# A change to a kernel

A Trainium2 kernel in raw Bass. Each change is traced through the code before it is run; then its result is given, and at the end why.

## The inputs

From the reference program:

~~~python
kernel_name = 'mk_gnn_ffn_d1_gnn_r8_297c6f'
~~~

The reference program's inputs, by name, type and shape:

~~~text
x: float32 [12500, 256]
src: int32 [200000]
dst: int32 [200000]
edge_weight: float32 [200000]
L0_gnn_weight: float32 [256, 256]
L0_gnn_b: float32 [256]
L0_ffn_gamma: float32 [256]
L0_ffn_beta: float32 [256]
L0_ffn_Wr: float32 [256, 8]
L0_ffn_br: float32 [8]
L0_ffn_W1: float32 [8, 256, 512]
L0_ffn_b1: float32 [8, 512]
L0_ffn_W2: float32 [8, 512, 256]
L0_ffn_b2: float32 [8, 256]
~~~

## The kernel

This version passes the check below. Parts that the changes do not touch are left out, as marked.

~~~python
from contextlib import ExitStack
import concourse.bass as bass
from concourse import mybir
F32 = mybir.dt.float32
I32 = mybir.dt.int32
U32 = mybir.dt.uint32
BF16 = mybir.dt.bfloat16
F16 = mybir.dt.float16
ALU = mybir.AluOpType
ACT = mybir.ActivationFunctionType
AX_X = mybir.AxisListType.X
P = 128
NODES, D = 12500, 256
EDGES = 200000
EXPERTS, HID = 8, 512
EPS = 1e-5
NT = -(-NODES // P)
TAIL = NODES - (NT - 1) * P
KD, KH = D // P, HID // P
PER = 16
COLS = NT * PER
# ... lines 22 to 24 left out
BINS = NT + 1
GRP = 4
GRPS = PER // GRP
CHAINS = 2 * GRP
STEPS = -(-((EDGES + NT * (P - 1)) // P) // (2 * PER)) * 2
SLOTT = STEPS * PER
# ... lines 31 to 33 left out
EROWS = 2 * P
NE = (2 * NODES + EXPERTS * (EROWS - 1)) // EROWS
# ... lines 36 to 39 left out
LANES = 7
TURNS = NT // LANES
assert TURNS * LANES == NT and TURNS % 2 == 0
HL = 2 * D
WSCALE = 64.0
HUGE = 3.0e38
def done(steps, name, i):
    return i * len(steps) + steps.index(name) + 1
def rounds(eng, n, body):
    body(0)
    with eng.Fori(1, n - 1) as i:
        body(i)
    body(n - 1)
def is_first(i):
    return isinstance(i, int) and i == 0
def is_last(i, n):
    return isinstance(i, int) and i == n - 1
LN_DVE = ("stats", "aggr", "rstd", "norm")
# ... lines 58 to 67 stand in the diff
    edges_sorted = nc.dram_tensor("edges_sorted", (NSLOT, 4), I32).ap()
    x1_rows = nc.dram_tensor("x1_rows", (NT * P, D), F32).ap()
    xn_rows = nc.dram_tensor("xn_rows", (NT * P, HL), F16).ap()
    expert_in = nc.dram_tensor("expert_in", (NE * EROWS, HL), F16).ap()
    expert_out = nc.dram_tensor("expert_out", (NE * EROWS, D), F32).ap()
    with ExitStack() as ctx:
        def sb(name, shape, dt=F32):
            return ctx.enter_context(nc.sbuf_tensor(name, shape, dt))
        def sem(name):
            return ctx.enter_context(nc.semaphore(name))
        def sem2(name):
            return [sem(f"{name}{i}") for i in range(2)]
        acc = sb("acc", [P, NT, D])
        flat = acc[:, :, :].rearrange("p t d -> p (t d)")
        wsize = EXPERTS * KD * HID // 2
        w1h, w1l = (flat[:, k * wsize:(k + 1) * wsize].bitcast(F16)
                    .rearrange("p (e k n) -> p e k n", e=EXPERTS, k=KD) for k in range(2))
        w2h, w2l = (flat[:, k * wsize:(k + 1) * wsize].bitcast(F16)
                    .rearrange("p (e k n) -> p e k n", e=EXPERTS, k=KH) for k in range(2, 4))
        b2_sb = flat[:, 4 * wsize:4 * wsize + EXPERTS * D].rearrange("p (e n) -> p e n", e=EXPERTS)
        assert 4 * wsize + EXPERTS * D <= NT * D
        csize = 2 * LANES * D
        got1, got2, x1_in, summed = (flat[:, k * csize:(k + 1) * csize]
# ... lines 91 to 97 stand in the diff
        late = recs_f.rearrange("p t w -> p (t w)")
        y_rt, xn_rt, xnT_rt = (late[:, k * LANES * D:(k + 1) * LANES * D].rearrange("p (s n) -> p s n", s=LANES)
                               for k in range(3))
# ... lines 101 to 103 left out
        ex_xT = late[:, 0:4 * EROWS].bitcast(F16).rearrange("p (s n) -> p s n", s=2)
        ex_hh, ex_hl = (late[:, 4 * EROWS * (1 + k):4 * EROWS * (2 + k)].bitcast(F16)
# ... lines 106 to 108 left out
        ramp = sb("ramp", [P, SLOTT])
        past = sb("past", [P, SLOTT], BF16)
        zeros = sb("zeros", [P, ZROWS * D])
        tri = sb("tri", [P, P], BF16)
        rest = sb("rest", [P, P], BF16)
        ones = sb("ones", [P, P], BF16)
        onesf = sb("onesf", [P, P])
        ident = sb("ident", [P, P])
        ident16 = sb("ident16", [P, P], F16)
        valid = sb("valid", [P, 1])
        eps = sb("eps", [P, 1])
        gw_sb = sb("gw_sb", [P, KD, D])
        gb_sb = sb("gb_sb", [P, D])
        gamma_sb = sb("gamma_sb", [P, D])
# ... lines 123 to 130 stand in the diff
        pairs_in = rows_flat[:, 0:2 * LANES * D].bitcast(F16).rearrange("p (b s n) -> p b s n", b=2, s=LANES)
        ex_h = rows_flat[:, 0:8 * EROWS].rearrange("p (s n) -> p s n", s=2)
        ex_y = rows_flat[:, 8 * EROWS:12 * EROWS].rearrange("p (s h n) -> p s h n", s=2, h=2)
        ex_x = rows_flat[:, 12 * EROWS:16 * EROWS].bitcast(F16).rearrange("p (s h n) -> p s h n", s=2, h=2)
        totals, base = (rows_flat[:, k * CHAINS * BINS:(k + 1) * CHAINS * BINS]
                        .rearrange("p (c b) -> p c b", c=CHAINS) for k in range(2))
        binsum = sb("binsum", [P, BINS])
        bintile_i = sb("bintile_i", [P, BINS], I32)
# ... lines 139 to 142 left out
        pos = sb("pos", [P, 2, PER])
# ... lines 144 to 149 left out
        stats = sb("stats", [P, 2, 6])
# ... lines 151 to 153 left out
        normed = sb("normed", [P, 2, D])
        normedT = sb("normedT", [P, 2, D])
        h_out = sb("h_out", [P, 2, D])
        rec_in = sb("rec_in", [P, 2, PER, 4], I32)
        rec_in_f = rec_in[:, :, :, :].bitcast(F32)
        pick = sb("pick", [P, 4, P])
# ... lines 160 to 165 stand in the diff
        picked = sb("picked", [P, NT])
        b1_rows = sb("b1_rows", [EXPERTS * KH, P])
        b1T = sb("b1T", [P, EXPERTS * KH])
# ... lines 169 to 177 left out
        tile_expert = sb("tile_expert", [1, NE], I32)
        dn = sb("dn", [P, NT])
        den = sb("den", [P, NT])
        slot_st = sb("slot_st", [P, 2, LANES, 2], I32)
        bank = [ctx.enter_context(nc.psum_tensor(f"bank{i}", [P, 512], F32)) for i in range(8)]
# ... lines 183 to 189 stand in the diff
        s_hot, s_hist = sem("s_hot"), sem("s_hist")
        s_mid, s_base, s_based, s_colT, s_ends, s_tbl = (sem(n) for n in (
            "s_mid", "s_base", "s_based", "s_colT", "s_ends", "s_tbl"))
        s_rank, s_read, s_count, s_red, s_pos = (sem(n) for n in (
            "s_rank", "s_read", "s_count", "s_red", "s_pos"))
        s_scat = sem2("s_scat")
        s_xin, s_ln_dve, s_ln_act, s_ln_pe, s_hst = (sem2(n) for n in (
            "s_xin", "s_ln_dve", "s_ln_act", "s_ln_pe", "s_hst"))
        s_recin = sem2("s_recin")
        s_row = [sem(f"s_row{k}") for k in range(PER)]
# ... lines 200 to 205 stand in the diff
        s_slots, s_etab = sem("s_slots"), sem("s_etab")
        s_pin, s_st_dve, s_disp = sem2("s_pin"), sem2("s_st_dve"), sem2("s_disp")
# ... lines 208 to 215 stand in the diff
            eng.wait_ge(s, value)
            eng.sem_inc(s_held[which], 1)
        def loads(eng, ap, top):
            return nc.values_load_multi_w_load_instructions(
                ap, engines=(eng.engine,), min_val=0, max_val=top, skip_runtime_bounds_check_because="a table of the program's own")[1]
        x_rows = x
        NP_ = NT // 2
# ... lines 223 to 225 left out
        def _(sp):
            def spread(ap, dst_sb, s):
                full = (P - 1) * COLS
                sp.dma_start(dst_sb[0:P - 1, :], ap[0:full].rearrange("(p t) -> p t", t=COLS)).then_inc(s, 16)
# ... lines 230 to 246 left out
            for k in range(NE * EROWS // (P * ZROWS)):
                sp.dma_start(zgrid[:, k * zn:(k + 1) * zn],
                             zeros[:, :].bitcast(F16)).then_inc(s_zeroed, 16)
            def node_tile(i):
                for sub in range(2):
                    t = 2 * i + sub
                    n = TAIL if is_last(i, NP_) and sub else P
                    if not is_first(i):
                        sp.wait_ge(s_ln_dve[sub], done(LN_DVE, "norm", i - 1))
                    sp.dma_start(xin[0:n, sub, :], x_rows[bass.ds(t * P, n), :]).then_inc(s_xin[sub], 16)
                for sub in range(2):
                    t = 2 * i + sub
                    sp.wait_ge(s_ln_act[sub], done(LN_ACT, "h", i))
                    sp.dma_start(h_rows[bass.ds(t * P, P), :], h_out[:, sub, :]).then_inc(s_hst[sub], 16)
            rounds(sp, NP_, node_tile)
            for sub in range(2):
                sp.wait_ge(s_scat[sub], 16 * PER * NP_)
            def sorted_step(i):
                for sub in range(2):
                    step = 2 * i + sub
                    if not is_first(i):
                        sp.wait_ge(s_sum, PER * (step - 1))
                    sp.dma_start(rec_in[:, sub, :, :],
                                 grid[:, bass.ds(step * PER, PER), :]).then_inc(s_recin[sub], 16)
            rounds(sp, STEPS // 2, sorted_step)
            x1_grid = x1_rows.rearrange("(t p) d -> p t d", p=P)
            xn_grid = xn_rows.rearrange("(t p) d -> p t d", p=P)
            sp.wait_ge(s_acc, SLOTT)
            for k in range(LANES):
# ... lines 276 to 282 stand in the diff
            def dispatch_turns(i):
                for b in range(2):
                    if not is_first(i):
                        sp.wait_ge(s_disp[b], 32 * LANES * i)
                    sp.dma_start(pairs_in[:, b], xn_grid[:, bass.ds(LANES * (2 * i + b), LANES), :])\
                        .then_inc(s_pin[b], 16)
            rounds(sp, TURNS // 2, dispatch_turns)
            for b in range(2):
                sp.wait_ge(s_disp[b], 32 * LANES * (TURNS // 2))
# ... lines 292 to 303 stand in the diff
                        .then_inc(s_exst[sub], 16)
            rounds(sp, NE // 2, expert_step)
            for sub in range(2):
                sp.wait_ge(s_exst[sub], 16 * (NE // 2))
            out_full = out[0:(NT - 1) * P, :].rearrange("(t p) d -> p t d", p=P)
            def combine_turns(i):
                for b in range(2):
                    if not is_first(i):
# ... lines 312 to 314 left out
                for b in range(2):
                    n = LANES - 1 if is_last(i, TURNS // 2) and b else LANES
                    sp.wait_ge(s_cdve[b], 2 * LANES * (i + 1))
                    sp.dma_start(out_full[:, bass.ds(LANES * (2 * i + b), n), :], summed[:, b, 0:n, :])\
                        .then_inc(s_out[b], 16)
            rounds(sp, TURNS // 2, combine_turns)
            sp.dma_start(out[(NT - 1) * P:NODES, :], summed[0:TAIL, 1, LANES - 1, :]).then_inc(s_out[1], 16)
            sp.wait_ge(s_out[0], 16 * (TURNS // 2))
            sp.wait_ge(s_out[1], 16 * (TURNS // 2) + 16)
        @block.gpsimd
# ... lines 325 to 330 stand in the diff
            g.memset(valid[:, :], 1.0).then_inc(s_const, 1)
            pool.wait_ge(s_const, 5)
            g.affine_select(out=tri[:, :], in_=tri[:, :], compare_op=ALU.is_gt, fill=0.0, base=0,
                            pattern=[[1, P]], channel_multiplier=-1).then_inc(s_const, 1)
            g.affine_select(out=rest[:, :], in_=rest[:, :], compare_op=ALU.is_ge, fill=0.0, base=0,
                            pattern=[[-1, P]], channel_multiplier=1).then_inc(s_const, 1)
            g.affine_select(out=ident[:, :], in_=ident[:, :], compare_op=ALU.not_equal, fill=1.0, base=0,
                            pattern=[[-1, P]], channel_multiplier=1).then_inc(s_const, 1)
            g.affine_select(out=valid[:, :], in_=valid[:, :], compare_op=ALU.is_ge, fill=0.0, base=TAIL - 1,
                            pattern=[[0, 1]], channel_multiplier=-1).then_inc(s_const, 1)
# ... lines 341 to 353 left out
            for sub in range(2):
                pool.wait_ge(s_hst[sub], 16 * NP_)
# ... lines 356 to 369 left out
            def dispatch_turns(i):
                for b in range(2):
                    held(pool, "pool", s_pin[b], 16 * (i + 1))
                    held(pool, "pool", s_st_dve[b], i + 1)
                    for k in range(LANES):
                        n = TAIL if is_last(i, TURNS // 2) and b and k == LANES - 1 else P
                        for c in range(2):
                            pool.indirect_dma_start(
# ... lines 378 to 380 left out
                                bounds_check=NE * EROWS - 1, oob_is_err=False).then_inc(s_disp[b], 16)
            rounds(pool, TURNS // 2, dispatch_turns)
            for sub in range(2):
                pool.wait_ge(s_exst[sub], 16 * (NE // 2))
            def fetch_turns(i):
                for b in range(2):
                    held(pool, "pool", s_cidx[b], i + 1)
                    for k in range(LANES):
                        n = TAIL if is_last(i, TURNS // 2) and b and k == LANES - 1 else P
                        for c, got in enumerate((got1, got2)):
                            pool.indirect_dma_start(
                                out=got[0:n, b, k, :], out_offset=None, in_=expert_out[:, :],
                                in_offset=bass.IndirectOffsetOnAxis(ap=slot_st[0:n, b, k, c:c + 1], axis=0),
                                bounds_check=NE * EROWS - 1, oob_is_err=False).then_inc(s_cg[b], 16)
            rounds(pool, TURNS // 2, fetch_turns)
        @block.tensor
        def _(pe):
# ... lines 398 to 414 stand in the diff
            for q in range(4):
# ... lines 416 to 428 stand in the diff
                for k in range(KD):
                    last = nc.tensor.transpose(bank[2 + sub][:, k * P:(k + 1) * P],
                                               normed[:, sub, k * P:(k + 1) * P], ident[:, :])
                last.then_inc(s_ln_pe[sub], 1)
            def ln_h(i, sub):
                pe.wait_ge(s_ln_act[sub], done(LN_ACT, "nT", i))
                for k in range(KD):
                    last = mm(bank[4 + sub][:, 0:D], normedT[:, sub, k * P:(k + 1) * P], gw_sb[:, k, :],
                              start=(k == 0), stop=(k == KD - 1))
                last.then_inc(s_ln_pe[sub], 1)
            pe.wait_ge(s_b1, 16)
            nc.tensor.transpose(bank[7][:, 0:EXPERTS * KH], b1_rows[:, :], ident[0:EXPERTS * KH, 0:EXPERTS * KH])\
                .then_inc(s_b1T, 1)
            pe.wait_ge(s_par, 16 * 6)
# ... lines 443 to 456 stand in the diff
                ln_T(i, 1)
                ln_h(i, 1)
            rounds(pe, NP_, sort_step)
            for sub in range(2):
                pe.wait_ge(s_ln_act[sub], done(LN_ACT, "h", NP_ - 1))
            def sum_step(i):
                for sub in range(2):
                    for k in range(PER):
# ... lines 465 to 472 left out
            def router_turn(i):
                pe.wait_ge(s_rt_dve, done(RT_DVE, "xn", i))
                for k in range(LANES):
                    if not is_first(i):
                        pe.wait_ge(s_rtT_act, LANES * i - LANES + k + 1)
                    for c in range(KD):
                        last = nc.tensor.transpose(bank[k][:, c * P:(c + 1) * P],
                                                   xn_rt[:, k, c * P:(c + 1) * P], ident[:, :])
                    last.then_inc(s_rtT_pe, 1)
                for k in range(LANES):
# ... lines 483 to 487 left out
                    for c in range(KD):
                        last = mm(bank[7][:, 0:EXPERTS], xnT_rt[:, k, c * P:(c + 1) * P], wr_sb[:, c, :],
                                  start=(c == 0), stop=(c == KD - 1))
                    last.then_inc(s_lg_pe, 1)
# ... lines 492 to 498 left out
            for q in range(2):
                last = mm(bank[2 + q][:, 0:half], ones[:, :], ch[:, q * half:(q + 1) * half], start=True, stop=True)
            last.then_inc(s_chp, 1)
            pe.wait_ge(s_ec, 1)
            mm(bank[6][0:EXPERTS, 0:1], eend[0:1, 0:EXPERTS], onesf[0:1, 0:1], start=True, stop=True).then_inc(s_ecs, 1)
            pe.wait_ge(s_etp, 1)
            mm(bank[7][0:1, 0:NE], ones[0:EXPERTS, 0:1], past[0:EXPERTS, 0:NE], start=True, stop=True).then_inc(s_ecs, 1)
            pe.wait_ge(s_wlow, 2 * EXPERTS)
            pe.wait_ge(s_etab, 1)
            def pairs_mm(dst_ap, left, right, first, last_one):
                for n, (a, b) in enumerate(((0, 0), (0, 1), (1, 0))):
# ... lines 510 to 517 stand in the diff
                    for h in range(2):
# ... lines 519 to 528 stand in the diff
                                 for t in (w1h, w1l)]
                            last = pairs_mm(bank[4 * sub + 1 + c // 2][:, c % 2 * EROWS:(c % 2 + 1) * EROWS],
# ... lines 531 to 536 stand in the diff
                        for c in range(KH):
                            at = c * EROWS + h * P
                            w = [t[:, bass.ds(exp[sub], 1), c, :].rearrange("p a n -> p (a n)")
                                 for t in (w2h, w2l)]
                            last = pairs_mm(bank[4 * sub + 3][:, h * D:(h + 1) * D],
                                            [ex_hh[:, sub, at:at + P], ex_hl[:, sub, at:at + P]], w,
                                            c == 0, c == KH - 1)
                    last.then_inc(s_ex_pe[sub], 1)
            rounds(pe, NE // 2, expert_step)
        @block.scalar
        def _(act):
            a = nc.scalar
            act.wait_ge(s_made, 7)
            def std_of(sub, s, wait_sem, value):
                act.wait_ge(wait_sem, value)
                a.activation(std[:, sub, :], mv[:, sub, 1:2], ACT.Sqrt, bias=eps[:, 0:1]).then_inc(s, 1)
            act.wait_ge(s_b1T, 1)
            a.copy(b1T[:, :], bank[7][:, 0:EXPERTS * KH]).then_inc(s_b1c, 1)
            def ln_tile(i):
                def take_T(sub):
                    act.wait_ge(s_ln_pe[sub], done(LN_PE, "nT", i))
                    a.copy(normedT[:, sub, :], bank[2 + sub][:, 0:D]).then_inc(s_ln_act[sub], 1)
                def take_h(sub):
                    if not is_first(i):
                        act.wait_ge(s_hst[sub], 16 * i)
                    act.wait_ge(s_ln_pe[sub], done(LN_PE, "h", i))
                    a.copy(h_out[:, sub, :], bank[4 + sub][:, 0:D]).then_inc(s_ln_act[sub], 1)
                std_of(0, s_ln_act[0], s_ln_dve[0], done(LN_DVE, "aggr", i))
                take_T(0)
                std_of(1, s_ln_act[1], s_ln_dve[1], done(LN_DVE, "aggr", i))
                take_h(0)
                take_T(1)
# ... lines 569 to 577 stand in the diff
                for k in range(LANES):
                    held(act, "act", s_lg_pe, LANES * i + k + 1)
                    a.copy(logits[:, bass.ds(LANES * i + k, 1), :].rearrange("p a e -> p (a e)"),
                           bank[7][:, 0:EXPERTS]).then_inc(s_lg_act, 1)
            rounds(act, TURNS, router_turn)
# ... lines 583 to 594 left out
            for e in range(EXPERTS):
                act.wait_ge(s_win[e % 2], 32 * (e // 2 + 1))
                for n, t in enumerate((w1h, w2h)):
                    a.activation(t[:, e].rearrange("p k n -> p (k n)"), w_in[:, e % 2, n, :], ACT.Copy,
                                 scale=WSCALE).then_inc(s_whigh, 1)
                if e + 2 < EXPERTS:
                    act.wait_ge(s_wlow, 2 * e + 2)
                    load_weights(e + 2)
# ... lines 603 to 613 stand in the diff
                        for c in range(2 * half, 2 * half + 2):
                            last = a.activation(ex_h[:, sub, c * EROWS:(c + 1) * EROWS],
                                                bank[4 * sub + 1 + half][:, c % 2 * EROWS:(c % 2 + 1) * EROWS],
# ... lines 617 to 622 stand in the diff
            v = nc.vector
            link_count = [0]
            def link(ins, s=s_mid):
                link_count[0] += 1
                ins.then_inc(s, 1)
                dve.wait_ge(s, link_count[0])
# ... lines 629 to 631 left out
            v.memset(ones[:, :], 1.0).then_inc(s_made, 1)
            v.memset(onesf[:, :], 1.0).then_inc(s_made, 1)
# ... lines 634 to 636 left out
            v.memset(fill_f[:, :, 1], 2.0 * P)
            v.memset(fill[:, :, 0], FAR).then_inc(s_zero, 1)
            dve.wait_ge(s_const, 1)
# ... lines 640 to 646 stand in the diff
            v.tensor_copy(recs[:, :, 0], dst_sb[:, :]).then_inc(s_recs, 1)
            v.tensor_copy(recs_f[:, :, 2], ew_sb[:, :]).then_inc(s_recs, 1)
            dve.wait_ge(s_recs, 4)
            link(v.tensor_scalar(em8[:, :], ramp[:, 0:EXPERTS], float(EXPERTS), None, ALU.subtract))
            dve.wait_ge(s_const, 9)
# ... lines 652 to 670 stand in the diff
            link(v.tensor_scalar(bintile_i[:, :], bintile_i[:, :], 7, None, ALU.arith_shift_right))
            link(v.tensor_copy(bintile[:, :], bintile_i[:, :]))
            link(v.tensor_tensor_scan(binend[:, :], onesf[:, 0:BINS], bintile[:, :], 0.0, ALU.mult, ALU.add))
            v.sem_inc(s_ends, 1)
            link(v.tensor_tensor(binsum[:, :], binend[:, :], bintile[:, :], ALU.subtract))
            link(v.tensor_scalar(base[:, 0, :], binsum[:, :], float(P), None, ALU.mult))
            for c in range(1, CHAINS):
                link(v.tensor_tensor(base[:, c, :], base[:, c - 1, :], totals[:, c - 1, :], ALU.add))
# ... lines 679 to 682 left out
            v.tensor_scalar(past[0:NT, :], ramp[0:NT, :], endcol[0:NT, 0:1], None, ALU.is_ge).then_inc(s_past, 1)
# ... lines 684 to 690 left out
            def positions(i, sub):
                t = 2 * i + sub
                dve.wait_ge(s_red, GRPS * t + GRPS)
                v.tensor_copy(pos_i[:, sub, :], pos[:, sub, :]).then_inc(s_pos, 1)
                dve.wait_ge(s_pos, done(POS, "int", t))
                v.tensor_scalar(pos_row[:, sub, :], pos_i[:, sub, :], P - 1, None, ALU.bitwise_and).then_inc(s_pos, 1)
                v.tensor_scalar(pos_col[:, sub, :], pos_i[:, sub, :], 7, None, ALU.arith_shift_right).then_inc(s_pos, 1)
                dve.wait_ge(s_pos, done(POS, "col", t))
                if not is_first(i):
                    dve.wait_ge(s_scat[sub], 16 * PER * i)
                v.scalar_tensor_tensor(out=addr[:, sub, :], in0=pos_row[:, sub, :], scalar=float(SLOTT),
                                       in1=pos_col[:, sub, :], op0=ALU.mult, op1=ALU.add).then_inc(s_pos, 1)
                v.tensor_copy(rec_out[:, sub, :, :], recs[:, bass.ds(PER * t, PER), :]).then_inc(s_pos, 1)
            def held_aggr(s, sub, value):
                held(dve, "dve", s, value)
                v.bn_aggr(mv[:, sub, :], stats[:, sub, :]).then_inc(s, 1)
            def sort_step(i):
# ... lines 708 to 735 stand in the diff
                    extract(3)
                    dve.wait_ge(s, done(LN_DVE, "rstd", i))
                    if not is_first(i):
                        dve.wait_ge(s_ln_pe[sub], done(LN_PE, "nT", i - 1))
                    v.tensor_scalar(normed[:, sub, :], xin[:, sub, :], mv[:, sub, 0:1], rstd[:, sub, 0:1],
                                    ALU.subtract, ALU.mult).then_inc(s, 1)
                    positions(i, sub)
            rounds(dve, NP_, sort_step)
            def make_pick(i, sub, k):
# ... lines 745 to 749 left out
                v.tensor_scalar(pick[:, k % 4, :], ramp[:, 0:P], rec_in_f[:, sub, k, 1:2],
                                rec_in_f[:, sub, k, 2:3], ALU.is_equal, ALU.mult).then_inc(s_pick, 1)
            def add_sum(i, sub, k, where):
# ... lines 753 to 757 left out
                v.tensor_tensor(place, place, bank[k % 4][:, 0:D], ALU.add).then_inc(s_acc, 1)
            def sum_step(i):
                for sub in range(2):
                    make_pick(i, sub, 0)
                    make_pick(i, sub, 1)
                    where = loads(dve, tile_bin[0:1, bass.ds(PER * (2 * i + sub), PER)], NT - 1)
                    for k in range(PER):
                        if k + 2 < PER:
                            make_pick(i, sub, k + 2)
                        add_sum(i, sub, k, where[k])
            dve.wait_ge(s_tbl, 8)
# ... lines 769 to 774 stand in the diff
                def lanes(name, one):
                    for k in range(LANES):
                        last = one(k)
# ... lines 778 to 812 stand in the diff
            numbers8 = em8[:, :].unsqueeze(1).broadcast_to([P, NT, EXPERTS])
            link(v.tensor_tensor(logits[:, :, :], logits[:, :, :],
                                 br_sb[:, :].unsqueeze(1).broadcast_to([P, NT, EXPERTS]), ALU.add))
            def largest(values, c, hot_c):
                link(v.tensor_reduce(vals[:, :, c], values, AX_X, ALU.max))
                link(v.tensor_tensor(hot_c, values, over_experts(vals[:, :, c]), ALU.is_equal))
                link(v.tensor_tensor(hot_c, hot_c, numbers8, ALU.mult))
# ... lines 820 to 825 left out
            v.tensor_tensor(dn[:, :], vals[:, :, 1], vals[:, :, 0], ALU.subtract).then_inc(s_exp, 1)
# ... lines 827 to 832 left out
            v.tensor_tensor(gate[:, :, 1], gate[:, :, 0], den[:, :], ALU.mult).then_inc(s_gate, 1)
# ... lines 834 to 873 left out
            for e in range(EXPERTS):
                for n, (high, low) in enumerate(((w1h, w1l), (w2h, w2l))):
                    dve.wait_ge(s_whigh, 2 * e + n + 1)
                    v.scalar_tensor_tensor(out=low[:, e].rearrange("p k n -> p (k n)"), in0=w_in[:, e % 2, n, :],
                                           scalar=WSCALE, in1=high[:, e].rearrange("p k n -> p (k n)"),
                                           op0=ALU.mult, op1=ALU.subtract).then_inc(s_wlow, 1)
# ... lines 880 to 888 left out
            def expert_step(i):
                exp = loads(dve, tile_expert[0:1, bass.ds(2 * i, 2)], EXPERTS - 1)
                for sub in range(2):
                    for half in range(2):
                        part = slice(half * 2 * EROWS, (half + 1) * 2 * EROWS)
                        dve.wait_ge(s_ex_act[sub], done(EX_ACT, ("gelu_a", "gelu_b")[half], i))
                        v.tensor_copy(ex_hh[:, sub, part], ex_h[:, sub, part]).then_inc(s_ex_dve[sub], 1)
                        dve.wait_ge(s_ex_dve[sub], done(EX_DVE, ("high_a", "high_b")[half], i))
                        v.tensor_tensor(ex_hl[:, sub, part], ex_h[:, sub, part], ex_hh[:, sub, part],
                                        ALU.subtract).then_inc(s_ex_dve[sub], 1)
                for sub in range(2):
                    if not is_first(i):
                        dve.wait_ge(s_exst[sub], 16 * i)
                    dve.wait_ge(s_ex_pe[sub], done(EX_PE, "down", i))
                    v.scalar_tensor_tensor(
                        out=ex_y[:, sub], in0=bank[4 * sub + 3][:, :].rearrange("p (h n) -> p h n", h=2),
                        scalar=1.0 / WSCALE, in1=b2_sb[:, bass.ds(exp[sub], 1), :].broadcast_to([P, 2, D]),
                        op0=ALU.mult, op1=ALU.add).then_inc(s_ex_dve[sub], 1)
            rounds(dve, NE // 2, expert_step)
            dve.wait_ge(s_gate, 1)
            for b in range(2):
                dve.wait_ge(s_disp[b], 32 * LANES * (TURNS // 2))
# ... lines 911 to 950 left out
~~~

## The check

Each version is built for the chip and then run in the instruction-level simulator with its race detector on. The run must end, and the outputs must be finite and agree with the reference within bounds. A version can fail by a data race, a semaphore race, a deadlock, NaN or inf, wrong values, a read of memory that it has not written, or a refusal by the build. The simulator fills memory that was never written with NaN and refuses most reads of bytes that still belong to an earlier tile.

## Change 1, to the kernel above

~~~diff
--- before.py
+++ after.py
@@ -58,10 +58,10 @@
 LN_ACT = ("std", "nT", "h")
 LN_PE = ("nT", "h")
 POS = ("int", "row", "col", "addr", "rec")
-RT_DVE = ("stats1", "aggr1", "rstd1", "y", "stats2", "aggr2", "rstd2", "scaled", "xn", "high", "low")
-RT_ACT = ("std1", "std2")
-EX_PE = ("xT", "up_a", "up_b", "down")
-EX_ACT = ("xT", "gelu_a", "gelu_b")
+RT_DVE = ("stats1", "aggr1", "rstd1", "shift1", "stats2", "aggr2", "scaled", "rstd2", "xn")
+RT_ACT = ("std1", "std2", "high")
+EX_PE = ("up_a", "up_b", "down")
+EX_ACT = ("gelu_a", "gelu_b")
 EX_DVE = ("high_a", "low_a", "high_b", "low_b", "y")
 def gnn_moe(nc, x, src, dst, edge_weight, gw, gb, gamma, beta, wr, br, w1, b1, w2, b2, out):
     h_rows = nc.dram_tensor("h_rows", (NT * P, D), F32).ap()
@@ -91,7 +91,7 @@
                                      .rearrange("p (b s n) -> p b s n", b=2, s=LANES) for k in range(4))
         recs = sb("recs", [P, COLS, 4], I32)
         recs_f = recs[:, :, :].bitcast(F32)
-        binf = recs_f[:, :, 3]
+        bins16 = sb("bins16", [P, COLS], BF16)
         src_sb, dst_sb = (flat[:, k * COLS:(k + 1) * COLS].bitcast(I32) for k in range(2))
         ew_sb = flat[:, 2 * COLS:3 * COLS]
         ramp_i = flat[:, 3 * COLS:3 * COLS + SLOTT].bitcast(I32)
@@ -123,8 +123,9 @@
         beta_sb = sb("beta_sb", [P, D])
         wr_sb = sb("wr_sb", [P, KD, EXPERTS])
         br_sb = sb("br_sb", [P, EXPERTS])
-        hot = sb("hot", [P, GRPS, GRP, BINS], BF16)
-        prod = sb("prod", [P, 2, GRP, BINS])
+        hot = sb("hot", [P, 2, BINS, PER], BF16)
+        numbers = sb("numbers", [P, BINS, PER], BF16)
+        prod = sb("prod", [P, 2, BINS, GRP])
         rows = sb("rows", [P, PER, D])
         rows_flat = rows[:, :, :].rearrange("p k d -> p (k d)")
         pairs_out = rows_flat[:, 0:LANES * D].bitcast(F16).rearrange("p (s n) -> p s n", s=LANES)
@@ -160,6 +161,7 @@
         stats_rt = sb("stats_rt", [P, LANES, 6])
         mv_rt = sb("mv_rt", [P, LANES, 2])
         std_rt = sb("std_rt", [P, LANES])
+        shift_rt = sb("shift_rt", [P, LANES])
         rstd_rt = sb("rstd_rt", [P, LANES])
         logits = sb("logits", [P, NT, EXPERTS])
         em8 = sb("em8", [P, EXPERTS])
@@ -183,7 +185,9 @@
         NG = GRP * BINS
         assert NG <= 512
         def counts(b):
-            return bank[b][:, 0:NG].rearrange("p (c b) -> p c b", c=GRP)
+            return bank[b][:, 0:NG].rearrange("p (b c) -> p b c", c=GRP)
+        def hot_of(sub, gidx):
+            return hot[:, sub, :, GRP * gidx:GRP * gidx + GRP]
         s_src, s_edge, s_par = sem("s_src"), sem("s_edge"), sem("s_par")
         s_const, s_made, s_recs = sem("s_const"), sem("s_made"), sem("s_recs")
         s_fill, s_zero, s_zeroed = sem("s_fill"), sem("s_zero"), sem("s_zeroed")
@@ -200,6 +204,7 @@
         s_pick, s_sum, s_acc = sem("s_pick"), sem("s_sum"), sem("s_acc")
         s_rt_dve, s_rt_act, s_rtT_pe, s_rtT_act, s_lg_pe, s_lg_act, s_x1st, s_xnst = (sem(n) for n in (
             "s_rt_dve", "s_rt_act", "s_rtT_pe", "s_rtT_act", "s_lg_pe", "s_lg_act", "s_x1st", "s_xnst"))
+        s_y, s_low = sem("s_y"), sem("s_low")
         s_b1, s_b1T, s_b1c, s_b2 = sem("s_b1"), sem("s_b1T"), sem("s_b1c"), sem("s_b2")
         s_ch, s_chp, s_m2, s_exp, s_ec, s_ecs, s_past, s_etp = (sem(n) for n in (
             "s_ch", "s_chp", "s_m2", "s_exp", "s_ec", "s_ecs", "s_past", "s_etp"))
@@ -208,8 +213,10 @@
         s_win, s_whigh, s_wlow = sem2("s_win"), sem("s_whigh"), sem("s_wlow")
         s_exin, s_ex_pe, s_ex_act, s_ex_dve, s_exst = (
             sem2("s_exin"), sem2("s_ex_pe"), sem2("s_ex_act"), sem2("s_ex_dve"), sem2("s_exst"))
+        s_exT_pe, s_exT_act = sem2("s_exT_pe"), sem2("s_exT_act")
         s_cx, s_cidx, s_cg, s_cdve, s_out = (sem2(n) for n in (
             "s_cx", "s_cidx", "s_cg", "s_cdve", "s_out"))
+        s_numbers = sem("s_numbers")
         s_gate, s_cleared = sem("s_gate"), sem("s_cleared")
         s_held = {n: sem(f"s_held_{n}") for n in ("pool", "act", "dve")}
         def held(eng, which, s, value):
@@ -276,7 +283,7 @@
                 sp.dma_start(x1_grid[:, k * TURNS:(k + 1) * TURNS, :],
                              acc[:, k * TURNS:(k + 1) * TURNS, :]).then_inc(s_x1st, 16)
             def router_turn(i):
-                sp.wait_ge(s_rt_dve, done(RT_DVE, "low", i))
+                sp.wait_ge(s_low, i + 1)
                 sp.dma_start(xn_grid[:, bass.ds(LANES * i, LANES), :], pairs_out).then_inc(s_xnst, 16)
             rounds(sp, TURNS, router_turn)
             sp.wait_ge(s_xnst, 16 * TURNS)
@@ -292,12 +299,15 @@
             sp.wait_ge(s_wlow, 2 * EXPERTS)
             in_grid = expert_in.rearrange("(t p) d -> p t d", p=P)
             out_grid = expert_out.rearrange("(t p) d -> p t d", p=P)
+            def load_rows(i, sub):
+                sp.dma_start(ex_x[:, sub], in_grid[:, bass.ds(2 * (2 * i + sub), 2), :]).then_inc(s_exin[sub], 16)
+            for sub in range(2):
+                load_rows(0, sub)
             def expert_step(i):
-                for sub in range(2):
-                    if not is_first(i):
-                        sp.wait_ge(s_ex_pe[sub], done(EX_PE, "xT", i - 1))
-                    sp.dma_start(ex_x[:, sub], in_grid[:, bass.ds(2 * (2 * i + sub), 2), :])\
-                        .then_inc(s_exin[sub], 16)
+                if not is_last(i, NE // 2):
+                    for sub in range(2):
+                        sp.wait_ge(s_exT_pe[sub], i + 1)
+                        load_rows(i + 1, sub)
                 for sub in range(2):
                     sp.wait_ge(s_ex_dve[sub], done(EX_DVE, "y", i))
                     sp.dma_start(out_grid[:, bass.ds(2 * (2 * i + sub), 2), :], ex_y[:, sub])\
@@ -325,6 +335,8 @@
         def _(pool):
             g = nc.gpsimd
             g.iota(ramp_i, [[1, SLOTT]], base=0, channel_multiplier=0).then_inc(s_const, 1)
+            g.iota(numbers[:, :, :], [[1, BINS], [0, PER]], base=0, channel_multiplier=0,
+                   allow_small_or_imprecise_dtypes=True).then_inc(s_numbers, 1)
             g.memset(tri[:, :], 1.0).then_inc(s_const, 1)
             g.memset(rest[:, :], 1.0).then_inc(s_const, 1)
             g.memset(ident[:, :], 0.0).then_inc(s_const, 1)
@@ -398,17 +410,20 @@
             mm = nc.tensor.matmul
             pe.wait_ge(s_made, 7)
             pe.wait_ge(s_const, 9)
-            def hist_step(t):
-                for gidx in range(GRPS):
-                    pe.wait_ge(s_hot, GRPS * t + gidx + 1)
-                    mm(counts(gidx % 2), ones[:, :], hot[:, gidx, :, :], start=is_first(t) and gidx < 2,
-                       stop=is_last(t, NT) and gidx >= GRPS - 2, skip_group_check=True).then_inc(s_hist, 1)
-            rounds(pe, NT, hist_step)
+            def hist_step(i):
+                for sub in range(2):
+                    pe.wait_ge(s_hot, 2 * i + sub + 1)
+                    for gidx in range(GRPS):
+                        last = mm(counts(gidx % 2), ones[:, :], hot_of(sub, gidx),
+                                  start=is_first(i) and sub == 0 and gidx < 2,
+                                  stop=is_last(i, NP_) and sub == 1 and gidx >= GRPS - 2, skip_group_check=True)
+                    last.then_inc(s_hist, 1)
+            rounds(pe, NP_, hist_step)
             pe.wait_ge(s_ends, 1)
             mm(bank[2][0:NT, 0:1], binend[0:1, 0:NT], onesf[0:1, 0:1], start=True, stop=True).then_inc(s_colT, 1)
             pe.wait_ge(s_base, 1)
             for b in range(2):
-                mm(counts(b), onesf[0:1, :], base[0:1, GRP * b:GRP * b + GRP, :], start=True, stop=False,
+                mm(counts(b), onesf[0:1, :], base[0:1, GRP * b:GRP * b + GRP, :].rearrange("p c b -> p b c"), start=True, stop=False,
                    skip_group_check=True).then_inc(s_based, 1)
             pe.wait_ge(s_past, 1)
             quarter = SLOTT // 4
@@ -416,13 +431,14 @@
                 mm(bank[3 + q][0:1, 0:quarter], ones[0:NT, 0:1], past[0:NT, q * quarter:(q + 1) * quarter],
                    start=True, stop=True).then_inc(s_tbl, 1)
             pe.wait_ge(s_tbl, 8)
-            def rank(t, gidx):
-                pe.wait_ge(s_hot, GRPS * NT + GRPS * t + gidx + 1)
-                mm(counts(gidx % 2), tri[:, :], hot[:, gidx, :, :], start=False, stop=False,
+            def rank(t, sub, gidx):
+                if gidx == 0:
+                    pe.wait_ge(s_hot, t + (NT + 1))
+                mm(counts(gidx % 2), tri[:, :], hot_of(sub, gidx), start=False, stop=False,
                    skip_group_check=True).then_inc(s_rank, 1)
-            def count(t, gidx):
+            def count(t, sub, gidx):
                 pe.wait_ge(s_read, GRPS * t + gidx + 1)
-                mm(counts(gidx % 2), rest[:, :], hot[:, gidx, :, :], start=False, stop=False,
+                mm(counts(gidx % 2), rest[:, :], hot_of(sub, gidx), start=False, stop=False,
                    skip_group_check=True).then_inc(s_count, 1)
             def ln_T(i, sub):
                 pe.wait_ge(s_ln_dve[sub], done(LN_DVE, "norm", i))
@@ -443,14 +459,14 @@
             def sort_step(i):
                 for sub in range(2):
                     t = 2 * i + sub
-                    rank(t, 0)
-                    rank(t, 1)
-                    count(t, 0)
-                    rank(t, 2)
-                    count(t, 1)
-                    rank(t, 3)
-                    count(t, 2)
-                    count(t, 3)
+                    rank(t, sub, 0)
+                    rank(t, sub, 1)
+                    count(t, sub, 0)
+                    rank(t, sub, 2)
+                    count(t, sub, 1)
+                    rank(t, sub, 3)
+                    count(t, sub, 2)
+                    count(t, sub, 3)
                     if sub == 0:
                         ln_T(i, 0)
                 ln_h(i, 0)
@@ -510,8 +526,7 @@
                     ins = mm(dst_ap, left[a], right[b], start=first and n == 0, stop=last_one and n == 2,
                              skip_group_check=True)
                 return ins
-            def expert_step(i):
-                exp = loads(pe, tile_expert[0:1, bass.ds(2 * i, 2)], EXPERTS - 1)
+            def turn_rows(i):
                 for sub in range(2):
                     bT = bank[4 * sub][:, :].bitcast(F16).rearrange("p (q h n) -> p q h n", q=4, h=2)
                     pe.wait_ge(s_exin[sub], 16 * (i + 1))
@@ -519,10 +534,13 @@
                         for q in range(4):
                             last = nc.tensor.transpose(bT[:, q, h, :], ex_x[:, sub, h, q * P:(q + 1) * P],
                                                        ident16[:, :])
-                    last.then_inc(s_ex_pe[sub], 1)
+                    last.then_inc(s_exT_pe[sub], 1)
+            turn_rows(0)
+            def expert_step(i):
+                exp = loads(pe, tile_expert[0:1, bass.ds(2 * i, 2)], EXPERTS - 1)
                 for sub in range(2):
                     xT = ex_xT[:, sub, :].rearrange("p (w k n) -> p w k n", w=2, k=KD)
-                    pe.wait_ge(s_ex_act[sub], done(EX_ACT, "xT", i))
+                    pe.wait_ge(s_exT_act[sub], i + 1)
                     for c in range(KH):
                         for k in range(KD):
                             w = [t[:, bass.ds(exp[sub], 1), k, c * P:(c + 1) * P].rearrange("p a n -> p (a n)")
@@ -531,6 +549,8 @@
                                             w, [xT[:, 0, k, :], xT[:, 1, k, :]], k == 0, k == KD - 1)
                         if c % 2:
                             last.then_inc(s_ex_pe[sub], 1)
+                if not is_last(i, NE // 2):
+                    turn_rows(i + 1)
                 for sub in range(2):
                     pe.wait_ge(s_ex_dve[sub], done(EX_DVE, "low_b", i))
                     for h in range(2):
@@ -569,9 +589,19 @@
                 take_h(1)
             rounds(act, NP_, ln_tile)
             def router_turn(i):
-                for n in range(2):
-                    act.wait_ge(s_rt_dve, done(RT_DVE, f"aggr{n + 1}", i))
+                def std_rt_of(name):
+                    act.wait_ge(s_rt_dve, done(RT_DVE, name, i))
                     a.activation(std_rt[:, :], mv_rt[:, :, 1], ACT.Sqrt, bias=eps[:, 0:1]).then_inc(s_rt_act, 1)
+                std_rt_of("aggr1")
+                held(act, "act", s_rt_dve, done(RT_DVE, "shift1", i))
+                for k in range(LANES):
+                    a.activation(y_rt[:, k, :], acc[:, bass.ds(LANES * i + k, 1), :].rearrange("p a d -> p (a d)"),
+                                 ACT.Identity, bias=shift_rt[:, k:k + 1], scale=rstd_rt[:, k:k + 1]).then_inc(s_y, 1)
+                std_rt_of("aggr2")
+                if not is_first(i):
+                    act.wait_ge(s_xnst, 16 * i)
+                act.wait_ge(s_rt_dve, done(RT_DVE, "xn", i))
+                a.copy(pairs_out[:, :, 0:D], xn_rt).then_inc(s_rt_act, 1)
                 for k in range(LANES):
                     act.wait_ge(s_rtT_pe, LANES * i + k + 1)
                     a.copy(xnT_rt[:, k, :], bank[k][:, 0:D]).then_inc(s_rtT_act, 1)
@@ -603,11 +633,13 @@
             act.wait_ge(s_etab, 1)
             act.wait_ge(s_wlow, 2 * EXPERTS)
             act.wait_ge(s_b1c, 1)
+            def take_xT(i):
+                for sub in range(2):
+                    act.wait_ge(s_exT_pe[sub], i + 1)
+                    a.copy(ex_xT[:, sub, :], bank[4 * sub][:, :].bitcast(F16)).then_inc(s_exT_act[sub], 1)
+            take_xT(0)
             def expert_step(i):
                 exp = loads(act, tile_expert[0:1, bass.ds(2 * i, 2)], EXPERTS - 1)
-                for sub in range(2):
-                    act.wait_ge(s_ex_pe[sub], done(EX_PE, "xT", i))
-                    a.copy(ex_xT[:, sub, :], bank[4 * sub][:, :].bitcast(F16)).then_inc(s_ex_act[sub], 1)
                 for sub in range(2):
                     for half in range(2):
                         held(act, "act", s_ex_pe[sub], done(EX_PE, ("up_a", "up_b")[half], i))
@@ -617,6 +649,8 @@
                                                 ACT.Gelu, bias=b1T[:, bass.ds(exp[sub] * KH + c, 1)],
                                                 scale=1.0 / WSCALE)
                         last.then_inc(s_ex_act[sub], 1)
+                if not is_last(i, NE // 2):
+                    take_xT(i + 1)
             rounds(act, NE // 2, expert_step)
         @block.vector
         def _(dve):
@@ -640,7 +674,7 @@
             link(v.tensor_copy(ramp[:, :], ramp_i))
             dve.wait_ge(s_src, 32)
             link(v.tensor_scalar(ramp_i[:, 0:COLS], src_sb[:, :], 7, None, ALU.arith_shift_right))
-            v.tensor_copy(binf, ramp_i[:, 0:COLS]).then_inc(s_recs, 1)
+            v.tensor_copy(bins16[:, :], ramp_i[:, 0:COLS]).then_inc(s_recs, 1)
             link(v.tensor_scalar(src_sb[:, :], src_sb[:, :], P - 1, None, ALU.bitwise_and))
             v.tensor_copy(recs_f[:, :, 1], src_sb[:, :]).then_inc(s_recs, 1)
             dve.wait_ge(s_edge, 64)
@@ -652,19 +686,19 @@
             link(v.tensor_copy(ident16[:, :], ident[:, :]))
             v.sem_inc(s_cleared, 1)
             dve.wait_ge(s_par, 16 * 6)
-            numbers = ramp[:, 0:BINS].unsqueeze(1).broadcast_to([P, GRP, BINS])
-            def one_hot(t, gidx):
-                cols = binf[:, bass.ds(PER * t + GRP * gidx, GRP)].unsqueeze(2).broadcast_to([P, GRP, BINS])
-                v.tensor_tensor(hot[:, gidx, :, :], numbers, cols, ALU.is_equal).then_inc(s_hot, 1)
-            def hist_step(t):
-                for gidx in range(GRPS):
-                    if not is_first(t):
-                        dve.wait_ge(s_hist, GRPS * t - GRPS + gidx + 1)
-                    one_hot(t, gidx)
-            rounds(dve, NT, hist_step)
-            dve.wait_ge(s_hist, GRPS * NT)
+            dve.wait_ge(s_numbers, 1)
+            def one_hot(t, sub):
+                cols = bins16[:, bass.ds(PER * t, PER)].unsqueeze(1).broadcast_to([P, BINS, PER])
+                v.tensor_tensor(hot[:, sub, :, :], numbers[:, :, :], cols, ALU.is_equal).then_inc(s_hot, 1)
+            def hist_step(i):
+                for sub in range(2):
+                    if not is_first(i):
+                        dve.wait_ge(s_hist, 2 * i + sub - 1)
+                    one_hot(2 * i + sub, sub)
+            rounds(dve, NP_, hist_step)
+            dve.wait_ge(s_hist, NT)
             for b in range(2):
-                link(v.tensor_copy(totals[:, GRP * b:GRP * b + GRP, :], counts(b)))
+                link(v.tensor_copy(totals[:, GRP * b:GRP * b + GRP, :], counts(b).rearrange("p b c -> p c b")))
             link(v.tensor_reduce(binsum[:, :], totals[:, :, :].rearrange("p c b -> p b c"), AX_X, ALU.add))
             link(v.tensor_scalar(binsum[:, :], binsum[:, :], float(P - 1), None, ALU.add))
             link(v.tensor_copy(bintile_i[:, :], binsum[:, :]))
@@ -708,28 +742,24 @@
                 for sub in range(2):
                     t = 2 * i + sub
                     s = s_ln_dve[sub]
-                    def hot_one(gidx):
-                        if not is_first(t):
-                            dve.wait_ge(s_count, GRPS * t - GRPS + gidx + 1)
-                        one_hot(t, gidx)
                     def extract(gidx):
                         dve.wait_ge(s_rank, GRPS * t + gidx + 1)
-                        v.tensor_tensor(prod[:, gidx % 2, :, :], hot[:, gidx, :, :], counts(gidx % 2),
+                        v.tensor_tensor(prod[:, gidx % 2, :, :], hot_of(sub, gidx), counts(gidx % 2),
                                         ALU.mult).then_inc(s_read, 1)
                         dve.wait_ge(s_read, GRPS * t + gidx + 1)
-                        v.tensor_reduce(pos[:, sub, GRP * gidx:GRP * gidx + GRP], prod[:, gidx % 2, :, :],
+                        v.tensor_reduce(pos[:, sub, GRP * gidx:GRP * gidx + GRP],
+                                        prod[:, gidx % 2, :, :].rearrange("p b c -> p c b"),
                                         AX_X, ALU.add).then_inc(s_red, 1)
-                    hot_one(0)
-                    hot_one(1)
+                    if not is_first(i):
+                        dve.wait_ge(s_count, GRPS * (t - 1))
+                    one_hot(t, sub)
                     dve.wait_ge(s_xin[sub], 16 * (i + 1))
                     v.bn_stats(stats[:, sub, :], xin[:, sub, :]).then_inc(s, 1)
                     v.tensor_tensor(acc[:, bass.ds(t, 1), :].rearrange("p a d -> p (a d)"), xin[:, sub, :],
                                     gb_sb[:, :], ALU.add)
                     extract(0)
                     held_aggr(s, sub, done(LN_DVE, "stats", i))
-                    hot_one(2)
                     extract(1)
-                    hot_one(3)
                     extract(2)
                     dve.wait_ge(s_ln_act[sub], done(LN_ACT, "std", i))
                     v.reciprocal(rstd[:, sub, :], std[:, sub, :]).then_inc(s, 1)
@@ -769,6 +799,9 @@
             dve.wait_ge(s_cleared, 2)
             rounds(dve, STEPS // 2, sum_step)
             dve.wait_ge(s_acc, SLOTT)
+            def low_parts(i):
+                dve.wait_ge(s_rt_act, done(RT_ACT, "high", i))
+                v.tensor_tensor(pairs_out[:, :, D:HL], xn_rt, pairs_out[:, :, 0:D], ALU.subtract).then_inc(s_low, 1)
             def router_turn(i):
                 def at(name):
                     return done(RT_DVE, name, i)
@@ -778,35 +811,41 @@
                     last.then_inc(s_rt_dve, 1)
                 def x1_of(k):
                     return acc[:, bass.ds(LANES * i + k, 1), :].rearrange("p a d -> p (a d)")
-                def norm_steps(n, source):
-                    lanes(f"stats{n}", lambda k: v.bn_stats(stats_rt[:, k, :], source(k)))
+                def stats_of(n, source):
+                    if n == 2:
+                        def one(k):
+                            dve.wait_ge(s_y, LANES * i + k + 1)
+                            return v.bn_stats(stats_rt[:, k, :], source(k))
+                    else:
+                        def one(k):
+                            return v.bn_stats(stats_rt[:, k, :], source(k))
+                    lanes(f"stats{n}", one)
                     held(dve, "dve", s_rt_dve, at(f"stats{n}"))
                     lanes(f"aggr{n}", lambda k: v.bn_aggr(mv_rt[:, k, :], stats_rt[:, k, :]))
+                    if n == 2:
+                        dve.wait_ge(s_rt_dve, at("aggr2"))
+                def rstd_of(n):
                     dve.wait_ge(s_rt_act, done(RT_ACT, f"std{n}", i))
                     v.reciprocal(rstd_rt[:, :], std_rt[:, :]).then_inc(s_rt_dve, 1)
                     dve.wait_ge(s_rt_dve, at(f"rstd{n}"))
-                norm_steps(1, x1_of)
-                lanes("y", lambda k: v.tensor_scalar(y_rt[:, k, :], x1_of(k), mv_rt[:, k, 0:1],
-                                                     rstd_rt[:, k:k + 1], ALU.subtract, ALU.mult))
-                held(dve, "dve", s_rt_dve, at("y"))
-                norm_steps(2, lambda k: y_rt[:, k, :])
+                stats_of(1, x1_of)
+                if not is_first(i):
+                    low_parts(i - 1)
+                rstd_of(1)
+                v.scalar_tensor_tensor(out=shift_rt[:, :], in0=mv_rt[:, :, 0], scalar=-1.0, in1=rstd_rt[:, :],
+                                       op0=ALU.mult, op1=ALU.mult).then_inc(s_rt_dve, 1)
+                stats_of(2, lambda k: y_rt[:, k, :])
                 lanes("scaled", lambda k: v.scalar_tensor_tensor(
                     out=y_rt[:, k, :], in0=y_rt[:, k, :], scalar=mv_rt[:, k, 0:1], in1=gamma_sb[:, :],
                     op0=ALU.subtract, op1=ALU.mult))
-                dve.wait_ge(s_rt_dve, at("scaled"))
+                rstd_of(2)
                 if not is_first(i):
                     dve.wait_ge(s_rtT_pe, LANES * i)
                 lanes("xn", lambda k: v.scalar_tensor_tensor(
                     out=xn_rt[:, k, :], in0=y_rt[:, k, :], scalar=rstd_rt[:, k:k + 1], in1=beta_sb[:, :],
                     op0=ALU.mult, op1=ALU.add))
-                dve.wait_ge(s_rt_dve, at("xn"))
-                if not is_first(i):
-                    dve.wait_ge(s_xnst, 16 * i)
-                v.tensor_copy(pairs_out[:, :, 0:D], xn_rt).then_inc(s_rt_dve, 1)
-                dve.wait_ge(s_rt_dve, at("high"))
-                v.tensor_tensor(pairs_out[:, :, D:HL], xn_rt, pairs_out[:, :, 0:D],
-                                ALU.subtract).then_inc(s_rt_dve, 1)
             rounds(dve, TURNS, router_turn)
+            low_parts(TURNS - 1)
             def over_experts(ap):
                 return ap.unsqueeze(2).broadcast_to([P, NT, EXPERTS])
             dve.wait_ge(s_lg_act, NT)
~~~

### Trace

1. Hunks in order.
- Step tuples: `RT_DVE` has 9 names, `RT_ACT` 3, `EX_PE` 3, `EX_ACT` 2.
- `binf` becomes `bins16` (bf16, [P, 1568]).
- `hot` becomes [P, 2, 99, 16]; new `numbers`; `prod` becomes [P, 2, 99, 4]; new `shift_rt`.
- `counts` becomes (b c); new `hot_of`.
- New semaphores `s_y`, `s_low`, `s_exT_pe`, `s_exT_act`, `s_numbers`.
- SP: the router store waits on `s_low`; `ex_x` loads run one step ahead.
- Pool: iota into `numbers`.
- PE: histogram per pair, base matmul rearranged, `rank`/`count` by `sub`, `turn_rows` hoisted (banks 0, 4).
- ACT: writes `y_rt` and the high half of `pairs_out`; `take_xT` hoisted.
- DVE: one `one_hot` per tile, new router order, `low_parts`.

2. Constants: NT = 98, NP_ = 49, COLS = 1568, BINS = 99, NG = 396, TURNS = 14; the printed line for NE gives (25000 + 2040) // 256 = 105. An odd NE disagrees with `NE // 2` steps of two tiles; lines 36 to 39 are left out, and the change keeps the bound `NE // 2` on all four engines.

3. Space per partition. `hot` is 6336 B before and after. `prod` stays 3168 B. Growth: `bins16` 3136 + `numbers` 3168 + `shift_rt` 28 = 6332 B. Printed large tensors: acc 100352, recs 25088, rows 16384, ramp and past (SLOTT = ceil(1659/32)·2·16 = 1664) 6656 + 3328. `ZROWS` and several allocations are left out, so the total cannot be formed. Nine semaphores are added (1+1+2+2+1 = 7 on recount).

4. Values. Bin numbers 0..98 are exact in bf16, so `is_equal` on `numbers` and `bins16` matches. `dve.wait_ge(s_numbers, 1)` orders the iota; `dve.wait_ge(s_recs, 4)` covers the `bins16` write. `recs[:, :, 3]` is no longer written, yet `v.tensor_copy(rec_out[:, sub, :, :], recs[:, bass.ds(PER * t, PER), :])` copies all four fields. Does anything write field 3? The four `s_recs` increments are `bins16`, field 1, field 0 and field 2; before the change they were fields 3, 1, 0, 2. No printed line fills `recs`; lines 629 to 636 and 640 to 646 hold memsets partly left out. `recs` is not aliased before the sort (`late` is used from the router on). So in `positions(0, 0)` the copy reads 16 words per partition that nothing wrote. The fill is NaN bits, read as I32, then scattered to `edges_sorted`; `make_pick` uses fields 1 and 2, the gather field 0. Field 3 reaches no arithmetic, but it is a read of unwritten memory, which the check names as a failure.

5. Histogram. DVE trip (i, sub) waits `s_hist >= 2i+sub-1`: (1,0) needs 1, the PE pass over slot 0; (1,1) needs 2; (48,1) needs 96, which is tile 95, slot 1. PE increments once per tile on the last matmul, and matmuls complete in program order (the Trainium skill, TensorE: Matmul & The Clock Gate). Total 98 = NT. `start` falls on the first matmul of banks 0 and 1 only. Output is 99 × 4 = 396 columns in the order of `hot_of`. The `totals` copy and the base matmul both swap to matching orders.

6. Sort. `s_hot` stands at 98 after the histogram; tile t brings it to 99 + t, equal to `t + (NT + 1)`. Overwriting slot `sub` for t ≥ 2 waits `s_count >= 4(t-1)`, all counts of tile t−2: t = 2 needs 4, t = 97 needs 384. Tiles 0 and 1 follow `s_hist >= NT`. DVE's read of `hot` in `extract` follows `s_rank`, which follows `s_hot`. The reduce over b gives [P, 4]. Deadlock? `one_hot(t)` depends only on tile t−2, which is looser than before.

7. Router, `y_rt` and statistics. Ticks for turn i: 9i + stats1 1, aggr1 2, rstd1 3, shift1 4, stats2 5, aggr2 6, scaled 7, rstd2 8, xn 9, the same order as emitted. `shift` reads `mv_rt` after rstd1 completed. ACT's write of `y_rt` waits shift1(i), later than xn(i−1), the last reader. std2 overwrites `std_rt` after aggr2. rstd2 overwrites `rstd_rt`: ACT's reads finished, since stats2 waited `s_y` up to 7i+7. aggr2 overwriting `mv_rt` follows the stats2 hold. `xn` reads `y_rt` after `at("rstd2")` = 8, which includes scaled at 7. aggr1(i) overwrites `mv_rt` after the stats1 hold, above scaled(i−1); std2(i−1) was awaited in `rstd_of(2)`. x·rstd − mean·rstd equals the old formula.

8. Router, `xn_rt` and `pairs_out`. ACT's high copy waits `s_xnst >= 16i` and xn(i). Store i−1 waits `s_low >= i`, from `low_parts(i-1)` early in DVE turn i, which needs high(i−1): no cycle. `low_parts(i-1)` writes the low half; store i−2 finished before high(i−1), which it awaits. xn(i) overwrites `xn_rt` read by `low_parts(i-1)` on the same engine: that instruction increments `s_low`, but the following reciprocal's completion is awaited, and the VectorE queue is strict FIFO (the Trainium skill, PSUM — Partial Sum Buffer). Also ACT's high(i) waits for store i−1. ACT's high(i−1) read precedes std1(i), awaited by `rstd_of(1)`. The last low half comes from `low_parts(13)`, bringing `s_low` to 14.

9. Experts. Load i+1 waits `s_exT_pe >= i+1`, the end of transposes i. `turn_rows(i+1)` overwrites bank 4·sub; `take_xT(i)` was awaited before up(i) through `s_exT_act >= i+1`. `take_xT(i+1)` overwrites `ex_xT` after the holds on up_b(i) for both subs. Up(i+1) writes banks 1, 2 after `take_xT(i+1)`, which follows gelu(i). Does down(i+1) overwrite bank 3 before y(i) read it? It waits low_b(i+1) on `s_ex_dve`, a count above y(i). Does gelu(i+1) overwrite `ex_h` before low(i) read it? It waits up(i+1), which PE issues after down(i), and down(i) waited low_b(i). high(i+1) follows y(i), which waited down(i). In loops `i` is symbolic and `is_last` is false, as needed; only the final trip skips the prefetch.

10. Operands. ACT Identity with [P,1] scale and bias pointers is a legal form. The base matmul's fp32 moving operand with stride 99 stays in partition 0. The 4-wide strided bf16 runs start element-aligned.

11. Weighing. The waits in steps 5 to 9 close and the layouts agree. The one fault certain on every schedule is step 4: field 3 of `recs` lost its only printed writer, and the first `positions` copy reads it. No build refusal follows from the printed lines; the space total is open. If the simulator only fills NaN and lets an I32 copy through, the unused field does no harm and the run passes. The forecast is a read of unwritten memory at `rec_out`.

Verdict before the run: it reads memory that it has not written, or goes out of bounds (chance of passing: 36 in 100).

### Result

The version read memory that it had not written, or went out of bounds.

~~~text
RuntimeError: Attempt to read data for sbuf tensor recs (id: 7) accessed memory that's partially uninitialized
~~~

## Trying a fix

Step 4 found this fault. The message's `recs` is the tensor whose field 3 lost its `binf` write, and "partially uninitialized" fits three written fields of four under the whole-record copy into `rec_out`. A repair must fill field 3 before `positions`; narrowing the copy would leave the same hole in the scattered `rec_out`.

~~~diff
--- before.py
+++ after.py
@@ -675,4 +675,5 @@
             dve.wait_ge(s_src, 32)
             link(v.tensor_scalar(ramp_i[:, 0:COLS], src_sb[:, :], 7, None, ALU.arith_shift_right))
+            link(v.tensor_copy(recs_f[:, :, 3], ramp_i[:, 0:COLS]))
             v.tensor_copy(bins16[:, :], ramp_i[:, 0:COLS]).then_inc(s_recs, 1)
             link(v.tensor_scalar(src_sb[:, :], src_sb[:, :], P - 1, None, ALU.bitwise_and))
~~~

The added copy fills all 1568 fourth words from `ramp_i`, and `link` waits for it before the histogram and `positions`. No space is added, and `s_recs` still ends at 4. `link` counts its own increment on `s_mid`; a left-out absolute wait on that semaphore would be a risk, though an unlikely one. The larger risk is a later fault in the new router or expert order that the early stop hid; the printed waits there close. Chance of passing: 80 in 100.

The patched version passed the check.

The run confirms that writing field 3 before `positions` is enough for the check; the patched version was not run on a chip. The patch cures the unwritten read and keeps `bins16`; no printed line computes with the value that it puts in field 3. Its `link` waits before the `bins16` write, which is earlier than `positions` needs. That narrowing the copy "would leave the same hole in the scattered `rec_out`" is a guess at left-out lines. "A repair must fill field 3 before `positions`" is too strict: leaving the field out of this copy and of every later read of it would do as well. The router and expert hunks were not tested alone.

## Why change 1 failed

The rule comes from the check: a version can fail by a read that covers any unwritten byte, whether or not the value is used later. Before the change `v.tensor_copy(binf, ramp_i[:, 0:COLS])` gave the fourth word its writer, although that copy served the histogram, and the whole-record copy relied on it unseen. The refused read is likely the one at t = 0. By the printed code a chip would likely only carry stale bits into `edges_sorted` unharmed; the scatter and gather lines are left out.

The trace in hindsight. Step 4 decided it. Step 3 is false in "Nine semaphores are added (1+1+2+2+1 = 7 on recount)": the count is 7. Step 3 is also false in "`hot` is 6336 B before and after": the old `[P, GRPS, GRP, BINS]` bf16 tile held 4 × 4 × 99 × 2 = 3168 B per partition and the new one holds 2 × 99 × 16 × 2 = 6336 B, so the growth is 6332 + 3168 = 9500 B. Step 4's "the gather field 0" rested on left-out lines, and so did its conclusion that nothing wrote field 3; the message confirms the gap in `recs`. Step 4 is false in counting lines 640 to 646 among those that "hold memsets partly left out": they stand whole in the diff and hold no memset. The result settles step 11's doubt: the simulator refuses the read while field 3 is unwritten, I32 copy or not. It also settles step 3's open space total, as the version built. The patched version keeps the waits of steps 5 to 9 unchanged, and the check accepted them. No second fault showed.

To carry over. When a change moves one field of an interleaved record tensor into a buffer of its own, list the remaining writers of each field and compare them with every copy that still reads the whole record; the vacated field needs a writer ordered before that copy, unless the copy and every later read leave the field out.
